# A change to a kernel

A Trainium2 kernel in Tile for eight cores. Each change is traced through the code before it is run; then its result is given, and at the end why.

## The inputs

From the reference program:

~~~python
kernel_name = 'mk_prb_d1_jaxref_r4_a31bfd'
_drawn_inputs = setup_float32
def setup_float32(seed: int=0):
    np.random.seed(seed)
    _w = jnp.asarray
    def _L0_attn_setup():
        import jax, jax.numpy as jnp
        import numpy as np
        import math
        B, L, D_MODEL = (2, 512, 256)
        NUM_HEADS = 16
        FEATURE_DIM = 16
        HEAD_DIM = D_MODEL // NUM_HEADS
        EPS = 1e-12
        def taylor_exp(x):
            d = x.shape[-1]
            r2 = math.sqrt(2.0)
            rd = math.sqrt(d)
            rrd = math.sqrt(rd)
            x2 = (x[..., :, None] * x[..., None, :]).reshape(*x.shape[:-1], d * d) / r2
            ones = jnp.ones_like(x[..., :1])
            return jnp.concatenate([ones, x / rrd, x2 / rd], axis=-1)
        key = jax.random.key(0)
        k0, k1, k2, k3, k4 = jax.random.split(key, 5)
        hidden_states = jax.random.normal(k0, (B, L, D_MODEL), dtype=jnp.float32)
        s = 1.0 / math.sqrt(D_MODEL)
        Wq = jax.random.normal(k1, (FEATURE_DIM * NUM_HEADS, D_MODEL), dtype=jnp.float32) * s
        Wk = jax.random.normal(k2, (FEATURE_DIM * NUM_HEADS, D_MODEL), dtype=jnp.float32) * s
        Wv = jax.random.normal(k3, (NUM_HEADS * HEAD_DIM, D_MODEL), dtype=jnp.float32) * s
        Wo = jax.random.normal(k4, (D_MODEL, NUM_HEADS * HEAD_DIM), dtype=jnp.float32) * s
        return {'hidden_states': hidden_states, 'Wq': Wq, 'Wk': Wk, 'Wv': Wv, 'Wo': Wo}
    _L0_attn_in = _L0_attn_setup()
    def _L0_ffn_setup():
        import jax, jax.numpy as jnp
        import numpy as np
        E = 8
        TOP_K = 2
        DIM = 256
        HID = 512
        key = jax.random.key(0)
        k1, k2, k3, k4, k5 = jax.random.split(key, 5)
        s = 0.02
        x = jax.random.normal(k1, (2, 512, DIM), dtype=jnp.float32)
        Wg = jax.random.normal(k2, (DIM, E), dtype=jnp.float32) * s
        W1 = jax.random.normal(k3, (E, DIM, HID), dtype=jnp.float32) * s
        W2 = jax.random.normal(k4, (E, DIM, HID), dtype=jnp.float32) * s
        W3 = jax.random.normal(k5, (E, HID, DIM), dtype=jnp.float32) * s
        return {'x': x, 'Wg': Wg, 'W1': W1, 'W2': W2, 'W3': W3}
    _L0_ffn_in = _L0_ffn_setup()
    _d = {'L0_attn_hidden_states': _L0_attn_in['hidden_states'], 'L0_attn_Wq': _L0_attn_in['Wq'], 'L0_attn_Wk': _L0_attn_in['Wk'], 'L0_attn_Wv': _L0_attn_in['Wv'], 'L0_attn_Wo': _L0_attn_in['Wo'], 'L0_ffn_Wg': _L0_ffn_in['Wg'], 'L0_ffn_W1': _L0_ffn_in['W1'], 'L0_ffn_W2': _L0_ffn_in['W2'], 'L0_ffn_W3': _L0_ffn_in['W3']}
    _x0 = _d['L0_attn_hidden_states']
    _d['L0_attn_hidden_states'] = jax.random.normal(jax.random.fold_in(jax.random.key(0), 1), (8, 512, 256), dtype=_x0.dtype)
    del _x0
    return _d
def setup_float32(seed=0):
    import zlib
    import numpy as np
    out = dict(_drawn_inputs(seed))
    spreads = {}
    factors = {'L0_ffn_Wg': 3.884, 'L0_ffn_W1': 3.387, 'L0_ffn_W2': 3.356, 'L0_ffn_W3': 3.354}
    for name, (base, spread) in spreads.items():
        noise = np.random.default_rng([zlib.crc32(name.encode()), seed]).standard_normal(out[name].shape)
        drawn = base * np.exp(spread * noise) if base else spread * noise
        out[name] = jnp.asarray(drawn.astype(out[name].dtype))
    for name, factor in factors.items():
        out[name] = (out[name] * factor).astype(out[name].dtype)
    return out
def setup_inputs():
    return {k: jnp.asarray(v).astype(jnp.bfloat16) for k, v in setup_float32(0).items()}
~~~

## The kernel

This version passes the check below.

~~~python
import concourse.bass as bass
import concourse.tile as tile
from concourse import mybir
F32 = mybir.dt.float32
BF16 = mybir.dt.bfloat16
U32 = mybir.dt.uint32
AF = mybir.ActivationFunctionType
OP = mybir.AluOpType
T, D, H, DH, E, HID = 512, 256, 16, 16, 8, 512
NT = T // 128
C = 96
GROUP = [list(range(8))]
def input_shard_spec():
    return {"L0_attn_hidden_states": (("core_a", "core_b", "hbm"), None, None)}
def kernel(tc: tile.TileContext, ins: dict, outs: list) -> None:
    nc = tc.nc
    x_d = ins["L0_attn_hidden_states"]
    out_d = outs[0]
    from contextlib import ExitStack
    with ExitStack() as st:
        cst = st.enter_context(tc.sbuf_pool(name="cst", bufs=1))
        wk = st.enter_context(tc.sbuf_pool(name="wk", bufs=3))
        psp = st.enter_context(tc.psum_pool(name="psp", bufs=7))
        accp = st.enter_context(tc.psum_pool(name="accp", bufs=1))
        drp = st.enter_context(tc.tile_pool(name="drp", bufs=1, space=bass.MemoryType.DRAM))
        def bank(shape, dt, name):
            return psp.tile(shape, dt, name=name, tag="ps")
        x_sb = cst.tile([128, NT, D], BF16, name="x_sb")
        xv = x_d[0].rearrange("(j p) c -> p j c", p=128)
        nc.sync.dma_start(out=x_sb[:, 0:2], in_=xv[:, 0:2])
        nc.scalar.dma_start(out=x_sb[:, 2:4], in_=xv[:, 2:4])
        wraw = {}
        def load_w(eng, n):
            wraw[n] = cst.tile([128, 2, D], BF16, name=f"raw_{n}")
            eng.dma_start(out=wraw[n][:], in_=ins[f"L0_attn_{n}"][:, :].rearrange("(k p) c -> p k c", p=128))
        load_w(nc.sync, "Wq")
        load_w(nc.scalar, "Wk")
        wg_sb = cst.tile([128, 2, E], BF16, name="wg_sb")
        nc.scalar.dma_start(out=wg_sb[:], in_=ins["L0_ffn_Wg"][:, :].rearrange("(k p) e -> p k e", p=128))
        load_w(nc.sync, "Wv")
        w1, w2, w3 = [], [], []
        def load_expert(e):
            for lst, n, kk, f in ((w1, "W1", 2, HID), (w2, "W2", 2, HID), (w3, "W3", 4, D)):
                t = cst.tile([128, kk, f], BF16, name=f"{n}_{e}")
                nc.sync.dma_start(out=t[:], in_=ins[f"L0_ffn_{n}"][e].rearrange("(k p) f -> p k f", p=128))
                lst.append(t)
        for e in range(3):
            load_expert(e)
        load_w(nc.sync, "Wo")
        load_expert(3)
        tiny = cst.tile([128, 1], F32, name="tiny")
        nc.vector.memset(tiny[:], 0.0)
        nc.scalar.activation(out=tiny[:], in_=tiny[:], func=AF.Silu)
        ident = cst.tile([128, 128], BF16, name="ident")
        nc.gpsimd.memset(ident[:], 0.0)
        nc.gpsimd.affine_select(out=ident[:], in_=ident[:], compare_op=OP.not_equal, fill=1.0, base=0,
                                pattern=[[-1, 128]], channel_multiplier=1)
        nhalf = cst.tile([128, NT], F32, name="nhalf")
        nc.vector.memset(nhalf[:], -0.5)
        ones = cst.tile([128, 128], BF16, name="ones")
        nc.vector.memset(ones[:], 1.0)
        par_i = cst.tile([128, 2], mybir.dt.int32, name="par_i")
        nc.gpsimd.iota(par_i[:], pattern=[[16, 2]], base=0, channel_multiplier=1)
        par_j = cst.tile([128, 2], mybir.dt.int32, name="par_j")
        nc.vector.tensor_scalar(out=par_j[:], in0=par_i[:], scalar1=4, scalar2=1,
                                op0=OP.logical_shift_right, op1=OP.bitwise_and)
        par = cst.tile([128, 2], F32, name="par")
        nc.vector.tensor_scalar(out=par[:], in0=par_j[:], scalar1=-0.25, scalar2=0.25, op0=OP.mult, op1=OP.add)
        tri = cst.tile([128, 128], BF16, name="tri")
        nc.gpsimd.affine_select(out=tri[:], in_=ones[:], compare_op=OP.is_ge, fill=0.0, base=0,
                                pattern=[[1, 128]], channel_multiplier=-1)
        iota8 = cst.tile([128, NT, E], F32, name="iota8")
        nc.gpsimd.iota(iota8[:], pattern=[[0, NT], [1, E]], base=0, channel_multiplier=0,
                       allow_small_or_imprecise_dtypes=True)
        iotace = cst.tile([128, C, E], BF16, name="iotace")
        slotp = cst.tile([128, 1], F32, name="slotp")
        v17 = cst.tile([128, NT, H, DH + 1], BF16, name="v17")
        st6 = cst.tile([128, NT, 6], F32, name="st6")
        mv = cst.tile([128, NT, 2], F32, name="mv")
        rstd = cst.tile([128, NT], F32, name="rstd")
        veps = cst.tile([128, NT], F32, name="veps")
        xn = cst.tile([128, NT, D], BF16, name="xn")
        def layernorm(hf):
            js = slice(2 * hf, 2 * hf + 2)
            for j in range(2 * hf, 2 * hf + 2):
                nc.vector.bn_stats(out=st6[:, j], in_=x_sb[:, j])
            for j in range(2 * hf, 2 * hf + 2):
                nc.vector.bn_aggr(out=mv[:, j], in_=st6[:, j])
            nc.vector.tensor_scalar(out=veps[:, js], in0=mv[:, js, 1], scalar1=1e-5, scalar2=None, op0=OP.add)
            nc.gpsimd.tensor_tensor(out=rstd[:, js], in0=veps[:, js], in1=nhalf[:, js], op=OP.pow)
        def normalize(hf):
            for j in range(2 * hf, 2 * hf + 2):
                nc.vector.tensor_scalar(out=xn[:, j], in0=x_sb[:, j], scalar1=mv[:, j, 0:1],
                                        scalar2=rstd[:, j:j + 1], op0=OP.subtract, op1=OP.mult)
        wT = {}
        def weight_T(n, evac):
            wT[n] = cst.tile([128, 2, D], BF16, name=f"T_{n}")
            ps = bank([128, 2, 2, 128], BF16, "wtp")
            for k in range(2):
                for j in range(2):
                    nc.tensor.transpose(ps[:, k, j], wraw[n][:, j, k * 128:(k + 1) * 128], ident[:])
            evac(out=wT[n][:].rearrange("p k c -> p (k c)"), in_=ps[:].rearrange("p k j c -> p (k j c)"))
        xnT = cst.tile([128, 2, 2, 256], BF16, name="xnT")
        def xn_T(hf, evac):
            ps = bank([128, 2, 2, 128], BF16, "xtp")
            for k in range(2):
                for j in range(2):
                    nc.tensor.transpose(ps[:, k, j], xn[:, 2 * hf + j, k * 128:(k + 1) * 128], ident[:])
            evac(out=xnT[:, hf].rearrange("p k t -> p (k t)"), in_=ps[:].rearrange("p k j c -> p (k j c)"))
        qe = cst.tile([128, 2, 2, 256], BF16, name="qe")
        qo = cst.tile([128, 2, 2, 256], BF16, name="qo")
        kT = cst.tile([128, 2, 2, 256], BF16, name="kT")
        qs = (qe, qo)
        def proj(hf):
            fl = lambda t: t[:, hf].rearrange("p m t -> p (m t)")
            for n in ("Wk", "Wq"):
                ps = bank([128, 2, 256], F32, "pj")
                for m in range(2):
                    for k in range(2):
                        nc.tensor.matmul(ps[:, m], lhsT=wT[n][:, k, m * 128:(m + 1) * 128], rhs=xnT[:, hf, k],
                                         start=(k == 0), stop=(k == 1))
                pf = ps[:].rearrange("p m t -> p (m t)")
                if n == "Wk":
                    nc.scalar.copy(out=fl(kT), in_=pf)
                else:
                    nc.scalar.activation(out=fl(qe), in_=pf, func=AF.Copy, scale=par[:, 0:1])
                    nc.vector.tensor_scalar(out=fl(qo), in0=pf, scalar1=par[:, 1:2], scalar2=None, op0=OP.mult)
        def proj_v(hf):
            ps = bank([128, 2, 256], F32, "vp")
            for jj in range(2):
                for k in range(2):
                    nc.tensor.matmul(ps[:, jj], lhsT=xnT[:, hf, k, jj * 128:(jj + 1) * 128], rhs=wT["Wv"][:, k],
                                     start=(k == 0), stop=(k == 1))
            nc.vector.tensor_copy(out=v17[:, hf * 2:hf * 2 + 2, :, 0:DH].rearrange("p j h d -> p (j h) d"),
                                  in_=ps[:].rearrange("p j (h d) -> p (j h) d", d=DH))
        base = cst.tile([128, NT, D], F32, name="base")
        att = {}
        def s_units(hf):
            lst = []
            for i in range(2 * hf + 2):
                n0 = max(256 * hf, 128 * i)
                W = 256 * hf + 256 - n0
                att[hf, i] = (cst.tile([128, H, W], BF16, name=f"att{hf}{i}"), n0)
                lst += [(hf, i, m, g2) for m in ((0, 1) if W == 256 else (None,)) for g2 in range(2)]
            return lst
        def s_unit(hf, i, m, g2):
            a, n0 = att[hf, i]
            W = a.shape[2]
            q0 = n0 - 256 * hf
            ms = (0, 1) if m is None else (m,)
            pss = [bank([128, 512], F32, f"s{u}") for u in range(2)]
            for z, mm in enumerate(ms):
                for b in range(2):
                    for u in range(2):
                        r = 32 * (2 * g2 + u)
                        o = (z * 2 + b) * W
                        nc.tensor.matmul(pss[u][:, o:o + W],
                                         lhsT=kT[r:r + 32, i // 2, mm, (i % 2) * 128:(i % 2) * 128 + 128],
                                         rhs=qs[b][r:r + 32, hf, mm, q0:q0 + W], start=True, stop=True)
            av = a[:].rearrange("p (m g u b) w -> p m g u (b w)", m=2, g=2, u=2)
            for u in range(2):
                if m is None:
                    nc.scalar.activation(out=av[:, :, g2, u], in_=pss[u][:].rearrange("p (m f) -> p m f", m=2),
                                         func=AF.Square, bias=1.0, scale=1.0)
                else:
                    nc.scalar.activation(out=av[:, m, g2, u], in_=pss[u][:], func=AF.Square, bias=1.0, scale=1.0)
            if n0 == 128 * i:
                for mm in ms:
                    h0 = mm * 8 + g2 * 4
                    nc.gpsimd.affine_select(out=a[:, h0:h0 + 4, 0:128], in_=a[:, h0:h0 + 4, 0:128],
                                            compare_op=OP.is_ge, fill=0.0, base=0, pattern=[[0, 4], [1, 128]],
                                            channel_multiplier=-1)
        sA, sB = s_units(0), s_units(1)
        layernorm(0)
        layernorm(1)
        weight_T("Wq", nc.scalar.copy)
        normalize(0)
        weight_T("Wk", nc.scalar.copy)
        xn_T(0, nc.vector.tensor_copy)
        proj(0)
        normalize(1)
        xT = cst.tile([128, 2, T], BF16, name="xT")
        ps = bank([128, 2, T], BF16, "xTp")
        for k in range(2):
            for j in range(NT):
                nc.tensor.transpose(ps[:, k, j * 128:(j + 1) * 128], x_sb[:, j, k * 128:(k + 1) * 128], ident[:])
        nc.vector.tensor_copy(out=xT[:, 0], in_=ps[:, 0])
        nc.scalar.copy(out=xT[:, 1], in_=ps[:, 1])
        s_unit(*sA[0])
        lgp = bank([128, 512], F32, "lgp")
        for j in range(NT):
            for k in range(2):
                nc.tensor.matmul(lgp[:, j * E:(j + 1) * E], lhsT=xT[:, k, j * 128:(j + 1) * 128], rhs=wg_sb[:, k],
                                 start=(k == 0), stop=(k == 1))
        for k in range(2):
            nc.tensor.matmul(lgp[:, NT * E:NT * E + E], lhsT=ones[:], rhs=wg_sb[:, k], start=(k == 0), stop=(k == 1))
        nc.gpsimd.iota(iotace[:], pattern=[[1, C], [0, E]], base=1, channel_multiplier=0,
                       allow_small_or_imprecise_dtypes=True)
        nc.gpsimd.iota(slotp[:], pattern=[[0, 1]], base=1, channel_multiplier=1,
                       allow_small_or_imprecise_dtypes=True)
        nc.gpsimd.memset(v17[:], 1.0)
        cs = cst.tile([128, E], F32, name="cs")
        nc.vector.tensor_copy(out=cs[:], in_=lgp[:, NT * E:NT * E + E])
        mcs = cst.tile([128, NT, E], F32, name="mcs")
        nc.vector.tensor_tensor(out=mcs[:], in0=cs[:].unsqueeze(1).to_broadcast([128, NT, E]),
                                in1=mv[:, :, 0:1].to_broadcast([128, NT, E]), op=OP.mult)
        cen = cst.tile([128, NT, E], F32, name="cen")
        nc.vector.tensor_tensor(out=cen[:], in0=lgp[:, :NT * E].rearrange("p (j e) -> p j e", e=E), in1=mcs[:],
                                op=OP.subtract)
        mx = cst.tile([128, NT, 8], F32, name="mx")
        mi = cst.tile([128, NT, 8], U32, name="mi")
        for j in range(NT):
            nc.vector.max(out=mx[:, j], in_=cen[:, j])
        for j in range(NT):
            nc.vector.max_index(out=mi[:, j], in_max=mx[:, j], in_values=cen[:, j])
        mif = cst.tile([128, NT, 2], F32, name="mif")
        nc.vector.tensor_copy(out=mif[:], in_=mi[:, :, 0:2])
        oh = []
        for s in range(2):
            o = cst.tile([128, NT, E], F32, name=f"oh{s}")
            nc.vector.tensor_tensor(out=o[:], in0=iota8[:], in1=mif[:, :, s:s + 1].to_broadcast([128, NT, E]),
                                    op=OP.is_equal)
            oh.append(o)
        mask = cst.tile([128, NT, E], BF16, name="mask")
        nc.vector.tensor_tensor(out=mask[:], in0=oh[0][:], in1=oh[1][:], op=OP.add)
        pp = bank([128, 512], F32, "pp")
        for j in range(NT):
            if j % 2:
                nc.tensor.matmul(pp[:, j * E:(j + 1) * E], lhsT=ones[:], rhs=mask[:, j - 1], start=True, stop=False)
            nc.tensor.matmul(pp[:, j * E:(j + 1) * E], lhsT=tri[:], rhs=mask[:, j], start=(j % 2 == 0), stop=True)
        posm = cst.tile([128, NT, E], BF16, name="posm")
        nc.vector.tensor_tensor(out=posm[:], in0=pp[:, :NT * E].rearrange("p (j e) -> p j e", e=E), in1=mask[:],
                                op=OP.mult)
        P = []
        for j in range(NT):
            t = cst.tile([128, C, E], BF16, name=f"P{j}")
            P.append(t)
        def build_P(j):
            nc.vector.tensor_tensor(out=P[j][:], in0=iotace[:], in1=posm[:, j].unsqueeze(1).to_broadcast([128, C, E]),
                                    op=OP.is_equal)
        build_P(0)
        build_P(1)
        dlt = cst.tile([128, NT], F32, name="dlt")
        nc.vector.tensor_tensor(out=dlt[:], in0=mx[:, :, 0], in1=mx[:, :, 1], op=OP.subtract)
        nc.vector.tensor_tensor(out=dlt[:], in0=dlt[:], in1=rstd[:], op=OP.mult)
        th = cst.tile([128, NT], F32, name="th")
        nc.scalar.activation(out=th[:], in_=dlt[:], func=AF.Tanh, scale=0.5)
        wt = cst.tile([128, NT, 2], F32, name="wt")
        nc.gpsimd.tensor_scalar(out=wt[:, :, 0], in0=th[:], scalar1=0.5, scalar2=0.5, op0=OP.mult, op1=OP.add)
        nc.gpsimd.tensor_scalar(out=wt[:, :, 1], in0=th[:], scalar1=-0.5, scalar2=0.5, op0=OP.mult, op1=OP.add)
        cb1 = cst.tile([128, NT, E], F32, name="cb1")
        cb2 = cst.tile([128, NT, E], F32, name="cb2")
        comb = cst.tile([128, NT, E], BF16, name="comb")
        nc.gpsimd.tensor_tensor(out=cb1[:], in0=oh[0][:], in1=wt[:, :, 0:1].to_broadcast([128, NT, E]), op=OP.mult)
        nc.gpsimd.tensor_tensor(out=cb2[:], in0=oh[1][:], in1=wt[:, :, 1:2].to_broadcast([128, NT, E]), op=OP.mult)
        nc.gpsimd.tensor_tensor(out=comb[:], in0=cb1[:], in1=cb2[:], op=OP.add)
        pc = cst.tile([128, 2, E, 2], BF16, name="pc")
        nc.gpsimd.tensor_copy(out=pc[:].rearrange("p h e j -> p h j e"),
                              in_=posm[:].rearrange("p (h j) e -> p h j e", j=2))
        pcT_ps = bank([32, 128], BF16, "pcT_ps")
        nc.tensor.transpose(pcT_ps[:], pc[:].rearrange("p h e j -> p (h e j)"), ident[:])
        pcT = cst.tile([32, 128], BF16, name="pcT")
        nc.vector.tensor_copy(out=pcT[:], in_=pcT_ps[:])
        pc_d = drp.tile([32, 128], BF16, name="pc_d")
        nc.sync.dma_start(out=pc_d[:], in_=pcT[:])
        PT, pb = [], []
        for hf in range(2):
            t = cst.tile([C, E * 2 * 128], BF16, name=f"pb{hf}")
            nc.sync.dma_start(out=t[:], in_=pc_d[hf * 16:hf * 16 + 16, :].rearrange("r t -> (r t)").partition_broadcast(C))
            pb.append(t)
            PT.append(cst.tile([C, E, 2, 128], BF16, name=f"PT{hf}"))
        def build_PT(hf):
            nc.vector.tensor_scalar(out=PT[hf][:].rearrange("c e j t -> c (e j t)"), in0=pb[hf][:],
                                    scalar1=slotp[:C], scalar2=None, op0=OP.is_equal)
        for e in range(4, E):
            load_expert(e)
        xg = [cst.tile([128, 2, E, C], BF16, name=f"xg{hf}") for hf in range(2)]
        wsl = [cst.tile([C, E], F32, name=f"wsl{hf}") for hf in range(2)]
        def dispatch(hf):
            g = xg[hf]
            for b in range(2):
                for k in range(2):
                    ps = bank([128, 512], F32, "gp")
                    for jj in range(2):
                        nc.tensor.matmul(ps[:, :C * E // 2], lhsT=xn[:, 2 * hf + jj, k * 128:(k + 1) * 128],
                                         rhs=P[2 * hf + jj][:, b * (C // 2):(b + 1) * (C // 2)].rearrange("p c e -> p (c e)"),
                                         start=(jj == 0), stop=(jj == 1))
                    (nc.vector.tensor_copy if b else nc.scalar.copy)(
                        out=g[:, k, :, b * (C // 2):(b + 1) * (C // 2)],
                        in_=ps[:, :C * E // 2].rearrange("p (c e) -> p e c", e=E))
        def slot_weights(hf):
            ps = bank([C, E], F32, "wps")
            for e in range(E):
                for jj in range(2):
                    nc.tensor.matmul(ps[:, e:e + 1], lhsT=P[2 * hf + jj][:, :, e], rhs=comb[:, 2 * hf + jj, e:e + 1],
                                     start=(jj == 0), stop=(jj == 1))
            nc.vector.tensor_copy(out=wsl[hf][:], in_=ps[:])
        acc = [None, None]
        act_t = {}
        y_t = {}
        def ffn_hg(hf, e):
            hp = bank([128, 4 * C], F32, "hp")
            gp = bank([128, 4 * C], F32, "gp2")
            for p, w in ((hp, w1[e]), (gp, w2[e])):
                for f in range(4):
                    for k in range(2):
                        nc.tensor.matmul(p[:, f * C:(f + 1) * C], lhsT=w[:, k, f * 128:(f + 1) * 128],
                                         rhs=xg[hf][:, k, e], start=(k == 0), stop=(k == 1))
            sl = wk.tile([128, 4 * C], BF16, name="sl")
            nc.scalar.activation(out=sl[:], in_=hp[:], func=AF.Silu)
            act = wk.tile([128, 4, C], BF16, name="act")
            nc.vector.tensor_tensor(out=act[:].rearrange("p f c -> p (f c)"), in0=gp[:], in1=sl[:], op=OP.mult)
            act_t[hf, e] = act
        def ffn_y(hf, e):
            yps = bank([C, D], F32, "yps")
            act = act_t[hf, e]
            for f in range(4):
                nc.tensor.matmul(yps[:], lhsT=act[:, f], rhs=w3[e][:, f], start=(f == 0), stop=(f == 3))
            ysb = wk.tile([C, D], BF16, name="ysb")
            if e % 2:
                nc.scalar.activation(out=ysb[:], in_=yps[:], func=AF.Copy, scale=wsl[hf][:, e:e + 1])
            else:
                nc.vector.tensor_scalar(out=ysb[:], in0=yps[:], scalar1=wsl[hf][:, e:e + 1], scalar2=None, op0=OP.mult)
            y_t[hf, e] = ysb
        def ffn_scatter(hf, e):
            if e == 0:
                acc[hf] = accp.tile([128, 2, D], F32, name="acc", tag="acc")
            for j2 in range(2):
                nc.tensor.matmul(acc[hf][:, j2], lhsT=PT[hf][:, e, j2], rhs=y_t[hf, e][:],
                                 start=(e == 0 and j2 == 0), stop=(e == E - 1 and j2 == 1))
        def av_tile(j):
            hf = j // 2
            yp = bank([128, H, DH + 1], F32, "yp")
            ypf = yp[:].rearrange("p h d -> p (h d)")
            for i in range(j + 1):
                nc.tensor.matmul(ypf, lhsT=(tri if i == j else ones)[:], rhs=v17[:, i].rearrange("p h d -> p (h d)"),
                                 start=(i == 0), stop=False)
            for h in range(H):
                for i in range(j + 1):
                    a, n0 = att[hf, i]
                    nc.tensor.matmul(yp[:, h], lhsT=a[:, h, j * 128 - n0:j * 128 - n0 + 128], rhs=v17[:, i, h],
                                     start=False, stop=(h == H - 1 and i == j))
            den = wk.tile([128, H], F32, name="den")
            nc.vector.tensor_scalar(out=den[:], in0=yp[:, :, DH], scalar1=2e-12, scalar2=None, op0=OP.add)
            nc.vector.reciprocal(out=den[:], in_=den[:])
            yn = wk.tile([128, H, DH], BF16, name="yn")
            nc.vector.tensor_tensor(out=yn[:], in0=yp[:, :, 0:DH], in1=den[:].unsqueeze(2).to_broadcast([128, H, DH]),
                                    op=OP.mult)
            tp = bank([128, 256], BF16, "ytp")
            ynf = yn[:].rearrange("p h d -> p (h d)")
            for k in range(2):
                nc.tensor.transpose(tp[:, k * 128:(k + 1) * 128], ynf[:, k * 128:(k + 1) * 128], ident[:])
            yT = wk.tile([128, 2, 128], BF16, name="yT")
            nc.vector.tensor_copy(out=yT[:].rearrange("p k n -> p (k n)"), in_=tp[:])
            op = bank([128, D], F32, "op")
            for k in range(2):
                nc.tensor.matmul(op[:], lhsT=yT[:, k], rhs=wT["Wo"][:, k], start=(k == 0), stop=(k == 1))
            nc.vector.tensor_tensor(out=base[:, j], in0=op[:], in1=x_sb[:, j], op=OP.add)
        def finish(hf):
            mine = cst.tile([128, 2 * D], BF16, name=f"mine{hf}")
            nc.vector.tensor_tensor(out=mine[:], in0=acc[hf][:].rearrange("p j c -> p (j c)"),
                                    in1=base[:, 2 * hf:2 * hf + 2].rearrange("p j c -> p (j c)"), op=OP.add)
            every = cst.tile([128, 8, 2 * D], BF16, name=f"every{hf}")
            with tc.collective(replica_groups=GROUP, shared_outs=[every[:]], sems=1) as cc:
                (recv,) = cc.sems
                cc.remote_dma_broadcast_einops(every[:], mine[:], remote_sem=recv, repeat="R p f -> S p R f")
                cc.wait_inc(recv, 16, acquire=[every[:]])
            for j in range(2):
                r0 = 256 * hf + 128 * j
                nc.sync.dma_start(out=out_d[:, r0:r0 + 128, :].rearrange("r p c -> p r c"),
                                  in_=every[:, :, j * D:(j + 1) * D])
        xn_T(1, nc.vector.tensor_copy)
        proj(1)
        for u in sA[1:3]:
            s_unit(*u)
        dispatch(0)
        weight_T("Wv", nc.scalar.copy)
        proj_v(0)
        slot_weights(0)
        build_P(2)
        build_P(3)
        rest = sA[3:] + sB
        nS = {k: n for k, n in zip([(h, e) for h in range(2) for e in range(E)],
                                   [1, 1, 1, 2, 1, 1, 1, 1, 1, 2, 2, 2, 1, 0, 0, 0])}
        units = [(h, e) for h in range(2) for e in range(E)]
        si = 0
        for t, (hf, e) in enumerate(units + [None, None] if False else units):
            ffn_hg(hf, e)
            for _ in range(nS[hf, e]):
                if si < len(rest):
                    s_unit(*rest[si])
                    si += 1
            if t >= 1:
                ffn_y(*units[t - 1])
            if t >= 2:
                ffn_scatter(*units[t - 2])
            if t == 0:
                build_PT(0)
            if t == 1:
                proj_v(1)
            if t == 2:
                weight_T("Wo", nc.vector.tensor_copy)
            if t == 4:
                av_tile(0)
            if t == 5:
                av_tile(1)
                dispatch(1)
                slot_weights(1)
                build_PT(1)
            if t == 9:
                finish(0)
            if t == 13:
                av_tile(2)
            if t == 14:
                av_tile(3)
        assert si == len(rest), (si, len(rest))
        ffn_y(*units[15])
        ffn_scatter(*units[14])
        ffn_scatter(*units[15])
        finish(1)
~~~

## The check

Each version is built for the chip and then run in the instruction-level simulator with its race detector on. The run must end, and the outputs must be finite and agree with the reference within bounds. A version can fail by a data race, a semaphore race, a deadlock, NaN or inf, wrong values, a read of memory that it has not written, or a refusal by the build. The simulator fills memory that was never written with NaN and refuses most reads of bytes that still belong to an earlier tile. Tile gives a tile its slot at its first write; tiles of one tag take their slots in the order in which the code first writes them, while other ready work may be reordered; a deadlock over slots is found when the kernel is built.

## Change 1, to the kernel above

~~~diff
--- before.py
+++ after.py
@@ -51,6 +51,11 @@
         tiny = cst.tile([128, 1], F32, name="tiny")
         nc.vector.memset(tiny[:], 0.0)
         nc.scalar.activation(out=tiny[:], in_=tiny[:], func=AF.Silu)
+        warm = cst.tile([128, 512], BF16, name="warm")
+        nc.vector.memset(warm[:], 0.0)
+        wps = bank([128, 512], F32, "wps")
+        for _ in range(10):
+            nc.tensor.matmul(wps[:], lhsT=warm[:, :128], rhs=warm[:], start=True, stop=True)
         ident = cst.tile([128, 128], BF16, name="ident")
         nc.gpsimd.memset(ident[:], 0.0)
         nc.gpsimd.affine_select(out=ident[:], in_=ident[:], compare_op=OP.not_equal, fill=1.0, base=0,
@@ -72,7 +77,7 @@
         iota8 = cst.tile([128, NT, E], F32, name="iota8")
         nc.gpsimd.iota(iota8[:], pattern=[[0, NT], [1, E]], base=0, channel_multiplier=0,
                        allow_small_or_imprecise_dtypes=True)
-        iotace = cst.tile([128, C, E], BF16, name="iotace")
+        iotac = cst.tile([128, C], BF16, name="iotac")
         slotp = cst.tile([128, 1], F32, name="slotp")
         v17 = cst.tile([128, NT, H, DH + 1], BF16, name="v17")
         st6 = cst.tile([128, NT, 6], F32, name="st6")
@@ -107,24 +112,20 @@
                 for j in range(2):
                     nc.tensor.transpose(ps[:, k, j], xn[:, 2 * hf + j, k * 128:(k + 1) * 128], ident[:])
             evac(out=xnT[:, hf].rearrange("p k t -> p (k t)"), in_=ps[:].rearrange("p k j c -> p (k j c)"))
-        qe = cst.tile([128, 2, 2, 256], BF16, name="qe")
-        qo = cst.tile([128, 2, 2, 256], BF16, name="qo")
+        q2 = cst.tile([128, 2, 2, 2, 256], BF16, name="q2")
         kT = cst.tile([128, 2, 2, 256], BF16, name="kT")
-        qs = (qe, qo)
         def proj(hf):
-            fl = lambda t: t[:, hf].rearrange("p m t -> p (m t)")
-            for n in ("Wk", "Wq"):
-                ps = bank([128, 2, 256], F32, "pj")
+            pss = {}
+            for n in ("Wq", "Wk"):
+                ps = pss[n] = bank([128, 2, 256], F32, "pj")
                 for m in range(2):
                     for k in range(2):
                         nc.tensor.matmul(ps[:, m], lhsT=wT[n][:, k, m * 128:(m + 1) * 128], rhs=xnT[:, hf, k],
                                          start=(k == 0), stop=(k == 1))
-                pf = ps[:].rearrange("p m t -> p (m t)")
-                if n == "Wk":
-                    nc.scalar.copy(out=fl(kT), in_=pf)
-                else:
-                    nc.scalar.activation(out=fl(qe), in_=pf, func=AF.Copy, scale=par[:, 0:1])
-                    nc.vector.tensor_scalar(out=fl(qo), in0=pf, scalar1=par[:, 1:2], scalar2=None, op0=OP.mult)
+            nc.scalar.activation(out=q2[:, hf, :, 0], in_=pss["Wq"][:], func=AF.Copy, scale=par[:, 0:1])
+            nc.vector.tensor_scalar(out=q2[:, hf, :, 1], in0=pss["Wq"][:], scalar1=par[:, 1:2], scalar2=None, op0=OP.mult)
+            nc.scalar.copy(out=kT[:, hf, 0], in_=pss["Wk"][:, 0])
+            nc.vector.tensor_copy(out=kT[:, hf, 1], in_=pss["Wk"][:, 1])
         def proj_v(hf):
             ps = bank([128, 2, 256], F32, "vp")
             for jj in range(2):
@@ -150,13 +151,11 @@
             ms = (0, 1) if m is None else (m,)
             pss = [bank([128, 512], F32, f"s{u}") for u in range(2)]
             for z, mm in enumerate(ms):
-                for b in range(2):
-                    for u in range(2):
-                        r = 32 * (2 * g2 + u)
-                        o = (z * 2 + b) * W
-                        nc.tensor.matmul(pss[u][:, o:o + W],
-                                         lhsT=kT[r:r + 32, i // 2, mm, (i % 2) * 128:(i % 2) * 128 + 128],
-                                         rhs=qs[b][r:r + 32, hf, mm, q0:q0 + W], start=True, stop=True)
+                for u in range(2):
+                    r = 32 * (2 * g2 + u)
+                    nc.tensor.matmul(pss[u][:, z * 2 * W:(z + 1) * 2 * W],
+                                     lhsT=kT[r:r + 32, i // 2, mm, (i % 2) * 128:(i % 2) * 128 + 128],
+                                     rhs=q2[r:r + 32, hf, mm, :, q0:q0 + W], start=True, stop=True)
             av = a[:].rearrange("p (m g u b) w -> p m g u (b w)", m=2, g=2, u=2)
             for u in range(2):
                 if m is None:
@@ -171,22 +170,20 @@
                                             compare_op=OP.is_ge, fill=0.0, base=0, pattern=[[0, 4], [1, 128]],
                                             channel_multiplier=-1)
         sA, sB = s_units(0), s_units(1)
+        weight_T("Wq", nc.scalar.copy)
         layernorm(0)
         layernorm(1)
-        weight_T("Wq", nc.scalar.copy)
-        normalize(0)
         weight_T("Wk", nc.scalar.copy)
-        xn_T(0, nc.vector.tensor_copy)
-        proj(0)
-        normalize(1)
         xT = cst.tile([128, 2, T], BF16, name="xT")
         ps = bank([128, 2, T], BF16, "xTp")
         for k in range(2):
             for j in range(NT):
                 nc.tensor.transpose(ps[:, k, j * 128:(j + 1) * 128], x_sb[:, j, k * 128:(k + 1) * 128], ident[:])
-        nc.vector.tensor_copy(out=xT[:, 0], in_=ps[:, 0])
+        nc.scalar.copy(out=xT[:, 0], in_=ps[:, 0])
         nc.scalar.copy(out=xT[:, 1], in_=ps[:, 1])
-        s_unit(*sA[0])
+        normalize(0)
+        xn_T(0, nc.vector.tensor_copy)
+        proj(0)
         lgp = bank([128, 512], F32, "lgp")
         for j in range(NT):
             for k in range(2):
@@ -194,11 +191,14 @@
                                  start=(k == 0), stop=(k == 1))
         for k in range(2):
             nc.tensor.matmul(lgp[:, NT * E:NT * E + E], lhsT=ones[:], rhs=wg_sb[:, k], start=(k == 0), stop=(k == 1))
-        nc.gpsimd.iota(iotace[:], pattern=[[1, C], [0, E]], base=1, channel_multiplier=0,
+        normalize(1)
+        nc.gpsimd.iota(iotac[:], pattern=[[1, C]], base=1, channel_multiplier=0,
                        allow_small_or_imprecise_dtypes=True)
         nc.gpsimd.iota(slotp[:], pattern=[[0, 1]], base=1, channel_multiplier=1,
                        allow_small_or_imprecise_dtypes=True)
         nc.gpsimd.memset(v17[:], 1.0)
+        s_unit(*sA[0])
+        s_unit(*sA[1])
         cs = cst.tile([128, E], F32, name="cs")
         nc.vector.tensor_copy(out=cs[:], in_=lgp[:, NT * E:NT * E + E])
         mcs = cst.tile([128, NT, E], F32, name="mcs")
@@ -231,15 +231,14 @@
         posm = cst.tile([128, NT, E], BF16, name="posm")
         nc.vector.tensor_tensor(out=posm[:], in0=pp[:, :NT * E].rearrange("p (j e) -> p j e", e=E), in1=mask[:],
                                 op=OP.mult)
-        P = []
-        for j in range(NT):
-            t = cst.tile([128, C, E], BF16, name=f"P{j}")
-            P.append(t)
-        def build_P(j):
-            nc.vector.tensor_tensor(out=P[j][:], in0=iotace[:], in1=posm[:, j].unsqueeze(1).to_broadcast([128, C, E]),
-                                    op=OP.is_equal)
-        build_P(0)
-        build_P(1)
+        P = [cst.tile([128, E, C], BF16, name=f"P{j}") for j in range(NT)]
+        def build_P(eng, j, b):
+            es = slice(b * 4, b * 4 + 4)
+            eng.tensor_tensor(out=P[j][:, es], in0=iotac[:].unsqueeze(1).to_broadcast([128, 4, C]),
+                              in1=posm[:, j, es].unsqueeze(2).to_broadcast([128, 4, C]), op=OP.is_equal)
+        for b in range(2):
+            for j in range(2):
+                build_P(nc.vector, j, b)
         dlt = cst.tile([128, NT], F32, name="dlt")
         nc.vector.tensor_tensor(out=dlt[:], in0=mx[:, :, 0], in1=mx[:, :, 1], op=OP.subtract)
         nc.vector.tensor_tensor(out=dlt[:], in0=dlt[:], in1=rstd[:], op=OP.mult)
@@ -250,51 +249,45 @@
         nc.gpsimd.tensor_scalar(out=wt[:, :, 1], in0=th[:], scalar1=-0.5, scalar2=0.5, op0=OP.mult, op1=OP.add)
         cb1 = cst.tile([128, NT, E], F32, name="cb1")
         cb2 = cst.tile([128, NT, E], F32, name="cb2")
-        comb = cst.tile([128, NT, E], BF16, name="comb")
         nc.gpsimd.tensor_tensor(out=cb1[:], in0=oh[0][:], in1=wt[:, :, 0:1].to_broadcast([128, NT, E]), op=OP.mult)
         nc.gpsimd.tensor_tensor(out=cb2[:], in0=oh[1][:], in1=wt[:, :, 1:2].to_broadcast([128, NT, E]), op=OP.mult)
-        nc.gpsimd.tensor_tensor(out=comb[:], in0=cb1[:], in1=cb2[:], op=OP.add)
-        pc = cst.tile([128, 2, E, 2], BF16, name="pc")
-        nc.gpsimd.tensor_copy(out=pc[:].rearrange("p h e j -> p h j e"),
+        pc = cst.tile([128, 2, 2, E, 2], BF16, name="pc")
+        nc.gpsimd.tensor_copy(out=pc[:, 0].rearrange("p h e j -> p h j e"),
                               in_=posm[:].rearrange("p (h j) e -> p h j e", j=2))
-        pcT_ps = bank([32, 128], BF16, "pcT_ps")
-        nc.tensor.transpose(pcT_ps[:], pc[:].rearrange("p h e j -> p (h e j)"), ident[:])
-        pcT = cst.tile([32, 128], BF16, name="pcT")
+        nc.gpsimd.tensor_tensor(out=pc[:, 1].rearrange("p h e j -> p h j e"),
+                                in0=cb1[:].rearrange("p (h j) e -> p h j e", j=2),
+                                in1=cb2[:].rearrange("p (h j) e -> p h j e", j=2), op=OP.add)
+        pcT_ps = bank([64, 128], BF16, "pcT_ps")
+        nc.tensor.transpose(pcT_ps[:], pc[:].rearrange("p a h e j -> p (a h e j)"), ident[:])
+        pcT = cst.tile([64, 128], BF16, name="pcT")
         nc.vector.tensor_copy(out=pcT[:], in_=pcT_ps[:])
-        pc_d = drp.tile([32, 128], BF16, name="pc_d")
+        pc_d = drp.tile([64, 128], BF16, name="pc_d")
         nc.sync.dma_start(out=pc_d[:], in_=pcT[:])
         PT, pb = [], []
         for hf in range(2):
-            t = cst.tile([C, E * 2 * 128], BF16, name=f"pb{hf}")
-            nc.sync.dma_start(out=t[:], in_=pc_d[hf * 16:hf * 16 + 16, :].rearrange("r t -> (r t)").partition_broadcast(C))
+            t = cst.tile([C, 2, E * 2 * 128], BF16, name=f"pb{hf}")
+            for a in range(2):
+                r0 = (a * 2 + hf) * 16
+                nc.sync.dma_start(out=t[:, a], in_=pc_d[r0:r0 + 16, :].rearrange("r t -> (r t)").partition_broadcast(C))
             pb.append(t)
             PT.append(cst.tile([C, E, 2, 128], BF16, name=f"PT{hf}"))
-        def build_PT(hf):
-            nc.vector.tensor_scalar(out=PT[hf][:].rearrange("c e j t -> c (e j t)"), in0=pb[hf][:],
-                                    scalar1=slotp[:C], scalar2=None, op0=OP.is_equal)
+        def build_PT(hf, q):
+            w = E * 2 * 128 // 2
+            sl_ = slice(q * w, (q + 1) * w)
+            nc.gpsimd.scalar_tensor_tensor(out=PT[hf][:].rearrange("c e j t -> c (e j t)")[:, sl_], in0=pb[hf][:, 0, sl_],
+                                           scalar=slotp[:C], in1=pb[hf][:, 1, sl_], op0=OP.is_equal, op1=OP.mult)
         for e in range(4, E):
             load_expert(e)
         xg = [cst.tile([128, 2, E, C], BF16, name=f"xg{hf}") for hf in range(2)]
-        wsl = [cst.tile([C, E], F32, name=f"wsl{hf}") for hf in range(2)]
-        def dispatch(hf):
-            g = xg[hf]
-            for b in range(2):
-                for k in range(2):
-                    ps = bank([128, 512], F32, "gp")
-                    for jj in range(2):
-                        nc.tensor.matmul(ps[:, :C * E // 2], lhsT=xn[:, 2 * hf + jj, k * 128:(k + 1) * 128],
-                                         rhs=P[2 * hf + jj][:, b * (C // 2):(b + 1) * (C // 2)].rearrange("p c e -> p (c e)"),
-                                         start=(jj == 0), stop=(jj == 1))
-                    (nc.vector.tensor_copy if b else nc.scalar.copy)(
-                        out=g[:, k, :, b * (C // 2):(b + 1) * (C // 2)],
-                        in_=ps[:, :C * E // 2].rearrange("p (c e) -> p e c", e=E))
-        def slot_weights(hf):
-            ps = bank([C, E], F32, "wps")
-            for e in range(E):
+        def dispatch(hf, b):
+            for k in range(2):
+                ps = bank([128, 4 * C], F32, "gp")
                 for jj in range(2):
-                    nc.tensor.matmul(ps[:, e:e + 1], lhsT=P[2 * hf + jj][:, :, e], rhs=comb[:, 2 * hf + jj, e:e + 1],
+                    nc.tensor.matmul(ps[:], lhsT=xn[:, 2 * hf + jj, k * 128:(k + 1) * 128],
+                                     rhs=P[2 * hf + jj][:, b * 4:b * 4 + 4].rearrange("p e c -> p (e c)"),
                                      start=(jj == 0), stop=(jj == 1))
-            nc.vector.tensor_copy(out=wsl[hf][:], in_=ps[:])
+                (nc.vector.tensor_copy if k else nc.scalar.copy)(
+                    out=xg[hf][:, k, b * 4:b * 4 + 4].rearrange("p e c -> p (e c)"), in_=ps[:])
         acc = [None, None]
         act_t = {}
         y_t = {}
@@ -318,9 +311,9 @@
                 nc.tensor.matmul(yps[:], lhsT=act[:, f], rhs=w3[e][:, f], start=(f == 0), stop=(f == 3))
             ysb = wk.tile([C, D], BF16, name="ysb")
             if e % 2:
-                nc.scalar.activation(out=ysb[:], in_=yps[:], func=AF.Copy, scale=wsl[hf][:, e:e + 1])
+                nc.scalar.copy(out=ysb[:], in_=yps[:])
             else:
-                nc.vector.tensor_scalar(out=ysb[:], in0=yps[:], scalar1=wsl[hf][:, e:e + 1], scalar2=None, op0=OP.mult)
+                nc.vector.tensor_copy(out=ysb[:], in_=yps[:])
             y_t[hf, e] = ysb
         def ffn_scatter(hf, e):
             if e == 0:
@@ -328,7 +321,8 @@
             for j2 in range(2):
                 nc.tensor.matmul(acc[hf][:, j2], lhsT=PT[hf][:, e, j2], rhs=y_t[hf, e][:],
                                  start=(e == 0 and j2 == 0), stop=(e == E - 1 and j2 == 1))
-        def av_tile(j):
+        yn_t, yT_t = {}, {}
+        def av_mm(j):
             hf = j // 2
             yp = bank([128, H, DH + 1], F32, "yp")
             ypf = yp[:].rearrange("p h d -> p (h d)")
@@ -343,15 +337,18 @@
             den = wk.tile([128, H], F32, name="den")
             nc.vector.tensor_scalar(out=den[:], in0=yp[:, :, DH], scalar1=2e-12, scalar2=None, op0=OP.add)
             nc.vector.reciprocal(out=den[:], in_=den[:])
-            yn = wk.tile([128, H, DH], BF16, name="yn")
+            yn = yn_t[j] = wk.tile([128, H, DH], BF16, name="yn")
             nc.vector.tensor_tensor(out=yn[:], in0=yp[:, :, 0:DH], in1=den[:].unsqueeze(2).to_broadcast([128, H, DH]),
                                     op=OP.mult)
+        def av_T(j):
             tp = bank([128, 256], BF16, "ytp")
-            ynf = yn[:].rearrange("p h d -> p (h d)")
+            ynf = yn_t[j][:].rearrange("p h d -> p (h d)")
             for k in range(2):
                 nc.tensor.transpose(tp[:, k * 128:(k + 1) * 128], ynf[:, k * 128:(k + 1) * 128], ident[:])
-            yT = wk.tile([128, 2, 128], BF16, name="yT")
+            yT = yT_t[j] = wk.tile([128, 2, 128], BF16, name="yT")
             nc.vector.tensor_copy(out=yT[:].rearrange("p k n -> p (k n)"), in_=tp[:])
+        def av_o(j):
+            yT = yT_t[j]
             op = bank([128, D], F32, "op")
             for k in range(2):
                 nc.tensor.matmul(op[:], lhsT=yT[:, k], rhs=wT["Wo"][:, k], start=(k == 0), stop=(k == 1))
@@ -369,51 +366,44 @@
                 r0 = 256 * hf + 128 * j
                 nc.sync.dma_start(out=out_d[:, r0:r0 + 128, :].rearrange("r p c -> p r c"),
                                   in_=every[:, :, j * D:(j + 1) * D])
+        s_unit(*sA[2])
+        dispatch(0, 0)
         xn_T(1, nc.vector.tensor_copy)
+        s_unit(*sA[3])
+        dispatch(0, 1)
         proj(1)
-        for u in sA[1:3]:
-            s_unit(*u)
-        dispatch(0)
-        weight_T("Wv", nc.scalar.copy)
-        proj_v(0)
-        slot_weights(0)
-        build_P(2)
-        build_P(3)
-        rest = sA[3:] + sB
-        nS = {k: n for k, n in zip([(h, e) for h in range(2) for e in range(E)],
-                                   [1, 1, 1, 2, 1, 1, 1, 1, 1, 2, 2, 2, 1, 0, 0, 0])}
         units = [(h, e) for h in range(2) for e in range(E)]
-        si = 0
-        for t, (hf, e) in enumerate(units + [None, None] if False else units):
+        S = sA[4:] + sB
+        F = {t: [[], []] for t in range(16)}
+        F[0] = [[lambda: s_unit(*S[0])], [lambda: weight_T("Wv", nc.vector.tensor_copy), lambda: build_PT(0, 0)]]
+        F[1] = [[lambda: s_unit(*S[1])], [lambda: proj_v(0), lambda: build_PT(0, 1)]]
+        F[2] = [[lambda: s_unit(*S[2])], [lambda: proj_v(1)]]
+        F[3] = [[lambda: s_unit(*S[3])], [lambda: weight_T("Wo", nc.vector.tensor_copy),
+                                         lambda: [build_P(nc.gpsimd, j, 0) for j in (2, 3)]]]
+        F[4] = [[lambda: s_unit(*S[4])], [lambda: av_mm(0), lambda: [build_P(nc.gpsimd, j, 1) for j in (2, 3)]]]
+        F[5] = [[lambda: s_unit(*S[5])], [lambda: av_T(0), lambda: dispatch(1, 0)]]
+        F[6] = [[lambda: s_unit(*S[6])], [lambda: av_mm(1), lambda: av_o(0), lambda: build_PT(1, 0)]]
+        F[7] = [[lambda: s_unit(*S[7])], [lambda: dispatch(1, 1), lambda: av_T(1), lambda: build_PT(1, 1)]]
+        F[8] = [[lambda: s_unit(*S[8])], [lambda: av_o(1), lambda: s_unit(*S[9])]]
+        F[9] = [[lambda: s_unit(*S[10])], [lambda: s_unit(*S[11])]]
+        F[10] = [[lambda: s_unit(*S[12])], [lambda: s_unit(*S[13])]]
+        F[11] = [[lambda: s_unit(*S[14])], [lambda: s_unit(*S[15])]]
+        F[12] = [[], [lambda: av_mm(2)]]
+        F[13] = [[lambda: av_T(2)], [lambda: av_mm(3)]]
+        F[14] = [[lambda: av_o(2)], [lambda: av_T(3)]]
+        F[15] = [[lambda: av_o(3)], []]
+        for t, (hf, e) in enumerate(units):
             ffn_hg(hf, e)
-            for _ in range(nS[hf, e]):
-                if si < len(rest):
-                    s_unit(*rest[si])
-                    si += 1
+            for f in F[t][0]:
+                f()
             if t >= 1:
                 ffn_y(*units[t - 1])
+            for f in F[t][1]:
+                f()
             if t >= 2:
                 ffn_scatter(*units[t - 2])
-            if t == 0:
-                build_PT(0)
-            if t == 1:
-                proj_v(1)
-            if t == 2:
-                weight_T("Wo", nc.vector.tensor_copy)
-            if t == 4:
-                av_tile(0)
-            if t == 5:
-                av_tile(1)
-                dispatch(1)
-                slot_weights(1)
-                build_PT(1)
             if t == 9:
                 finish(0)
-            if t == 13:
-                av_tile(2)
-            if t == 14:
-                av_tile(3)
-        assert si == len(rest), (si, len(rest))
         ffn_y(*units[15])
         ffn_scatter(*units[14])
         ffn_scatter(*units[15])
~~~

### Trace

1. The diff in order, without judgement.
   - Adds `warm` (SBUF, 1024 B), one `ps` bank `wps` and ten matmuls.
   - `iotace` [128,C,E] becomes `iotac` [128,C].
   - `qe`/`qo` become `q2` [128,2,2,2,256]. `proj` holds two `ps` banks and splits its evacuations over ScalarE and VectorE.
   - `s_unit` issues one 2W-wide matmul per (z,u).
   - Set-up is reordered, with `sA[0]` and `sA[1]` after `lgp`.
   - `P[j]` becomes [128,E,C], built by halves through an engine argument.
   - `comb` and `wsl` go. `pc` becomes [128,2,2,E,2], `pcT`/`pc_d` get 64 rows and `pb` gets two planes.
   - `build_PT` moves to GpSimd as `scalar_tensor_tensor`.
   - `dispatch(hf,b)` works by expert half, and `ffn_y` copies plainly.
   - `av_tile` splits into `av_mm`, `av_T`, `av_o`. The table `F` replaces `nS`.

2. Warm-up. `nc.vector.memset(warm[:], 0.0)` writes all 512 columns before `rhs=warm[:]` reads them. The output is 512 fp32, one bank. No instruction reads `wps`. Its release therefore depends on the matmuls alone, and each has `start=True`. Whatever takes that slot later is first written by TensorE, in issue order.

3. `q2` and `proj`. `q2[:, hf, :, 0]` is [128,2,256], as is `pss["Wq"][:]`. The even plane is scaled by `par[:, 0:1]` and the odd by `par[:, 1:2]`, as before. Groups m=0 and m=1 share a bank: m=0 finishes its k=1 before the start of m=1 clears the bank's written bits, so no partial sum is lost. ScalarE and VectorE now read the two halves of the Wk bank; the Trainium skill's PSUM page calls two engines on one bank at the same time a collision. Both accesses are of one tile, and Tile serialises any same-bank pair of engines within a tensor. That closes the race.

4. `s_unit` arithmetic. For W=256, m given: z=0, output columns 0:512, rhs `q2[r:r+32, hf, mm, :, q0:q0+W]` streams b=0 then b=1, 512 columns. For `sA[4]`: i=1, n0=128, W=128, q0=128, two z trips write 0:256 and 256:512. The reader `"p (m g u b) w -> p m g u (b w)"` expects b outer and w inner, matching the stream; the None form reads (m f) with f=256, matching z. Does the row tiling collide? u=0 and u=1 use different row tiles but separate banks `pss[u]`, and g2 changes only in the next unit with newly allocated tiles. The out AP is 2-D and the rhs 3-D with equal counts, 512 or 256. The rhs allows several free dimensions. Whether the builder compares ranks is not printed.

5. Set-up order. `weight_T("Wq")` needs only `wraw` and `ident`. `normalize(0)` follows `layernorm`, then `xn_T(0)`, `proj(0)`, then `sA[0]`, `sA[1]`, which read hf=0 only. `lgp` stays live over four s-banks until `cen` reads it: five slots of seven, and the Square activations that free s-banks do not depend on `cen`. No slot cycle.

6. `P` and `dispatch`. `iotac` holds 1..96, written by the GpSimd iota before `build_P(nc.vector, ...)`. Operands broadcast to [128,4,96], and the output slice is the same shape. `dispatch(0,0)` reads experts 0–3 of P[0] and P[1], all four builds being earlier. Output is 384 fp32 = 1536 B, inside one bank. For hf=1, builds for b=0 are in F[3] and `dispatch(1,0)` in F[5]; b=1 is in F[4] and `dispatch(1,1)` in F[7]. `xg[1]` is first read at t=8. All halves have a prior writer.

7. `pc` layout. The row index is a*32+h*16+e*2+j. `r0 = (a * 2 + hf) * 16` gives 0 and 32 for hf=0, 16 and 48 for hf=1: positions and weights. Both planes of `pc` are written by GpSimd before the transpose, [128,64] to [64,128]. The add's output has free dimensions h, j, e: three, which the three-dimensional tensor-tensor layout holds. `pb` rows flatten as (e j t), equal to PT's order.

8. `build_PT`. w = 1024, so q=0 covers experts 0–3 and q=1 experts 4–7. The result is (position == slot) * weight. Unselected tokens have position 0, and slots begin at 1, so they give 0. Weighting moves from `ysb` to PT; the sum over slots is the same up to bf16 rounding, and `comb` was bf16 too. Positions up to 256 are exact in bf16. PT[0] halves are built at t=0 and t=1, first read by `ffn_scatter` at t=2; expert 4 is read at t=6. PT[1] is built at t=6 and 7, first read at t=10. Is the operation legal? All operands are in SBUF from partition 0, not PSUM, and `slotp[:C]` is a written fp32 pointer scalar. The Trainium skill does not say that GpSimd lacks this operation, or `is_equal` on tensors, but it does not list them either. This remains a doubt.

9. The table. `sA` has 4+2 = 6 units; `sB` has 4+4+4+2 = 14. S = 2+14 = 16, and F uses indices 0..15 once each. `av_mm(0)` at t=4 needs att[0,0], units `sA[0..3]`, done before the loop, and `v17[:,0]` from `proj_v(0)` at t=1. `av_mm(1)` at t=6 needs S[0], S[1]. `av_mm(2)` at t=12 needs S[2..13], complete at t=10; `av_mm(3)` at t=13 needs S[14], S[15] from t=11. `weight_T("Wo")` at t=3 precedes `av_o(0)` at t=6. S[2] with hf=1 follows `proj(1)`, and `proj_v(1)` at t=2 follows `xn_T(1)`.

10. Tails and slots. `finish(0)` at t=9 follows scatter of unit 7 in the same trip, with base[0] from t=6 and base[1] from t=8. `acc[1]` is first written at t=10, after acc[0]'s reader. `av_o(2)` at t=14 and `av_o(3)` at t=15 fill base before `finish(1)`. In `wk`, with three slots, at most two `act` and two `ysb` are live: at t the scatter reads `ysb` of t-2 after that of t-1 is written. `yn` of j=2 is read by `av_T(2)` before `av_mm(3)` writes another. Each `ps` tile is read within its own function. No cycle over slots.

11. Space. Growth is mainly 8192 B from the two `pb` tiles and 1024 B from `warm`, less about 1.4 KiB from `iotace`. Experts take 48 KiB, att 40, `every` 16, `pb` 16, and the rest brings the total to roughly 183 KiB, well below about 208 KiB.

12. Weighing. No missing writer, wrong index, unordered access or slot cycle was found. The riskiest new access is the GpSimd `scalar_tensor_tensor` on `pb`; its data are closed by `nc.sync.dma_start(out=t[:, a], ...)` writing both planes, leaving only operation legality and the rank of the wide matmul's rhs as possible build refusals. The forecast is a pass.

Verdict before the run: it passes the check (chance of passing: 72 in 100).

### Result

The version was refused by the build.

~~~text
ValueError: I-473: Engine Pool is invalid for TensorScalarPtr instruction. Must be DVE. A scalar_tensor_tensor runs only on the Vector engine (DVE), and the compiler refuses the program. Use nc.vector.scalar_tensor_tensor
~~~

## Trying a fix

Step 8 found this place and left it as a doubt: the message I-473 says that Engine Pool is invalid for the instruction and that scalar_tensor_tensor runs only on DVE. The one such call is `nc.gpsimd.scalar_tensor_tensor` in `build_PT`. One repair is to issue it on VectorE, operands unchanged.

~~~diff
--- before.py
+++ after.py
@@ -275,5 +275,5 @@
             w = E * 2 * 128 // 2
             sl_ = slice(q * w, (q + 1) * w)
-            nc.gpsimd.scalar_tensor_tensor(out=PT[hf][:].rearrange("c e j t -> c (e j t)")[:, sl_], in0=pb[hf][:, 0, sl_],
+            nc.vector.scalar_tensor_tensor(out=PT[hf][:].rearrange("c e j t -> c (e j t)")[:, sl_], in0=pb[hf][:, 0, sl_],
                                            scalar=slotp[:C], in1=pb[hf][:, 1, sl_], op0=OP.is_equal, op1=OP.mult)
         for e in range(4, E):
~~~

VectorE is the engine the message names, and both tensors and the pointer scalar `slotp[:C]` are in SBUF from partition 0, so no quadrant mismatch arises. No byte or slot is added; `PT` keeps its writers before its readers. The remaining risk is a second refusal that this one hid: the gpsimd `tensor_tensor` with `is_equal` in `build_P`, or the 3-D rhs of the wide matmul. Passing is still the likelier outcome. Chance of passing: 77 in 100.

The patched version was refused by the build.

~~~text
AssertionError: tensor_tensor on nc.gpsimd: is_equal with in0 dt.bfloat16, in1 dt.bfloat16 and out dt.bfloat16 has no Pool-engine datapath: with a floating-point out the Pool engine runs only pow, or add, subtract and mult on floating-point inputs (neuron-cc: NCC_IBIR766 "the Pool engine only supports pow/add/subtract/mult for float TensorTensor", or NCC_IXCG966 / NCC_IXCG083 when in0 is a 32- or 64-bit integer); use nc.vector.tensor_tensor
~~~

### A second try, on top of the first

The first fault is gone and another that it hid now shows. The message refuses a `tensor_tensor` on nc.gpsimd that does `is_equal` with bfloat16 inputs and output: with a floating-point output the Pool engine runs only pow, add, subtract and mult. `build_P` does `op=OP.is_equal` on BF16 `iotac` and `posm` into BF16 `P[j]`. Its set-up calls pass `nc.vector`; those of the table pass `nc.gpsimd`, in F[3] for b=0 and in F[4] for b=1, and the change set off both. One repair is to give these four builds VectorE. Both table lines need it, since mending one leaves the same refusal. Changing the call sites keeps the split by halves and the engine argument. The other gpsimd `tensor_tensor` calls use pow, mult or add and may stay.

~~~diff
--- before.py
+++ after.py
@@ -380,6 +380,6 @@
         F[2] = [[lambda: s_unit(*S[2])], [lambda: proj_v(1)]]
         F[3] = [[lambda: s_unit(*S[3])], [lambda: weight_T("Wo", nc.vector.tensor_copy),
-                                         lambda: [build_P(nc.gpsimd, j, 0) for j in (2, 3)]]]
-        F[4] = [[lambda: s_unit(*S[4])], [lambda: av_mm(0), lambda: [build_P(nc.gpsimd, j, 1) for j in (2, 3)]]]
+                                         lambda: [build_P(nc.vector, j, 0) for j in (2, 3)]]]
+        F[4] = [[lambda: s_unit(*S[4])], [lambda: av_mm(0), lambda: [build_P(nc.vector, j, 1) for j in (2, 3)]]]
         F[5] = [[lambda: s_unit(*S[5])], [lambda: av_T(0), lambda: dispatch(1, 0)]]
         F[6] = [[lambda: s_unit(*S[6])], [lambda: av_mm(1), lambda: av_o(0), lambda: build_PT(1, 0)]]
~~~

All eight halves of `P` then come from VectorE, in the form the set-up calls already use. The halves still precede `dispatch(1, 0)` and `dispatch(1, 1)`, and no byte or slot is added. Construction had passed the wide matmuls of the first units before this message, which eases the doubt over their rhs. What remains is a later build stage or a wrong value, neither of which the code suggests. Chance of passing: 88 in 100.

The patched version passed the check.

The run confirms both repairs together: with the `scalar_tensor_tensor` and the four `build_P` calls of F[3] and F[4] on VectorE, the version builds and agrees with the reference; it was not run on a chip. The patch cures the fault for the check. It gives up the change's move of this work to GpSimd. The printed code shows no further place to mend.

## Why change 1 failed

Two rules decide the case, and both come from the messages: a `scalar_tensor_tensor` is an instruction of the Vector engine alone, and on Pool a two-tensor comparison with a floating-point output has no datapath. Shapes, slots and order play no part. Before the change `build_PT` used `nc.vector.tensor_scalar` and `build_P` used `nc.vector.tensor_tensor`, so neither rule was touched.

On a chip. The build refuses this version, so no program exists and nothing reaches a chip.

The trace in hindsight. Step 8 reached the right line and asked "Is the operation legal?", then answered only about memory, start partition and the scalar. It left "a doubt", and step 12 still forecast a pass at 72. The printed code gave warning: the `nc.gpsimd` arithmetic calls in the passing kernel are `tensor_tensor` and `tensor_scalar`, so nothing there showed a `scalar_tensor_tensor`, with two tensors and a scalar, on Pool.

Step 6 checked the `nc.gpsimd` builds in F[3] and F[4] for order only. Step 8's words "or `is_equal` on tensors" raised their legality and left it open, and the second run refused them. There too the passing kernel gave warning: its `tensor_tensor` calls on Pool use pow, mult and add, while its comparisons by `tensor_tensor` are all on `nc.vector`. Step 12 named the rank of the wide matmul's rhs as the other possible refusal; the patched version passes with that matmul unchanged.

Step 10's "Each `ps` tile is read within its own function" is false: `wps` is never read, as step 2 says. Step 11's "about 1.4 KiB" is about 1.3 KiB, since the 1536 B of `iotace` become the 192 B of `iotac`; its conclusion is not affected.

To carry over. When a change moves an instruction to another engine or fuses two into one there, check that the engine has that very instruction with that very operation and dtype: a `scalar_tensor_tensor` runs on the Vector engine only, and with a floating-point output Pool runs a `tensor_tensor` only for pow, or for add, subtract and mult on floating-point inputs, so not for `is_equal`.
